# Relational graph convolution, gated residual, layer norm and ternary feed-forward

A Trainium2 kernel in raw Bass, and a series of changes to it. Each change is traced through the code, then its result is given.

SP streams 128-row weight slices into `w_stage`; ACT copies each into `w_hi`, Pool subtracts to get `w_lo`, and PE multiplies the transposed node tiles (`xt_hi`, `xt_lo`) with them, unit by unit. ACT copies the PSUM results into `evict` and SP stores them to DRAM, except where DVE adds a unit straight into `agg`. Beside these products, ACT and DVE scale gathered rows into `msg_hi` and `msg_lo`, PE sums each pair of chunks through `onehot`, and DVE adds the sums to `agg`. From late in the last unit on, PE transposes the aggregated tiles and computes the gate, while ACT, Pool and DVE form the gated residual and its layer norm for each of ten 125-row tiles. Semaphore counts, written out by hand on every engine, order all of this and the reuse of `extra`, `gath`, `agg`, `evict` and `w_stage`.

## The inputs

The reference program's inputs, by name, type and shape:

~~~text
x: float32 [1250, 1024]
src: int32 [20000]
dst: int32 [20000]
edge_type_8: int32 [20000]
L0_gnn_weight: float32 [8, 1024, 1024]
L0_gnn_root: float32 [1024, 1024]
L0_gnn_bias: float32 [1024]
L0_gnn_w_gate: float32 [2048, 1024]
L0_gnn_b_gate: float32 [1024]
L0_ffn_weight: float32 [1024, 1024]
L0_ffn_gamma: float32 [1024]
L0_ffn_beta: float32 [1024]
~~~

## The kernel

This version passes the check below. Parts that the changes do not touch are left out, as marked.

~~~python
import contextlib
from contextlib import ExitStack
import concourse.bass as bass
from concourse import mybir
F32, F32R = mybir.dt.float32, mybir.dt.float32r
F16, BF16, I32 = mybir.dt.float16, mybir.dt.bfloat16, mybir.dt.int32
ALU = mybir.AluOpType
ACT = mybir.ActivationFunctionType
AX = mybir.AxisListType
P = 128
N, D, R, E = 1250, 1024, 8, 20000
TP = 125
NT = N // TP
KT = D // P
H = 512
NH = D // H
EC = E // TP
PAIRS = (E + NT * (2 * P - 1)) // (2 * P)
CH = 2 * PAIRS
AHEAD = 4
GS = 2 * AHEAD
CHX = CH + GS
STG = 4
NB = 5
LN_EPS = 1e-5
MAGIC = 1.5 * 2.0 ** 23
assert PAIRS % AHEAD == 0 and EC % NB == 0
def build(nc, x, src, dst, etype, wall, bias, bgate, wffn, gamma, beta, out):
    ctx = ExitStack()
    with ctx:
        def sb(name, shape, dt):
            return ctx.enter_context(nc.sbuf_tensor(name, shape, dt))
        def sem(name):
            return ctx.enter_context(nc.semaphore(name))
        y_dram = [nc.dram_tensor(f"y_dram{j}", [R * N, H], F32, kind="Internal").ap() for j in range(NH)]
        rz_dram = nc.dram_tensor("rz_dram", [2 * NH * N, H], F32, kind="Internal").ap()
        agg_dram = nc.dram_tensor("agg_dram", [N, H], F32, kind="Internal").ap()
        inv_dram = nc.dram_tensor("inv_dram", [P * NT * R, 1], F32, kind="Internal").ap()
        tern_dram = nc.dram_tensor("tern_dram", [KT * P, D], BF16, kind="Internal").ap()
        y2_dram = nc.dram_tensor("y2_dram", [N, D], F32, kind="Internal").ap()
        xn_dram = nc.dram_tensor("xn_dram", [N, D], F32, kind="Internal").ap()
# ... lines 42 to 65 left out
        def bank(name):
            return ctx.enter_context(nc.psum_tensor(name, [P, H], F32))
# ... lines 68 to 74 left out
        MB = len(mb)
        big = agg[:, :, :].rearrange("p t c -> p (t c)")
        gbig = gath[:, :, :].rearrange("p s c -> p (s c)")
        T = [big[:, i * D:(i + 1) * D] for i in range(5)]
        G = [gbig[:, i * D:(i + 1) * D] for i in range(3)]
        EV = evict[:, :, :].rearrange("p s c -> p (s c)")
        X0, X1 = extra[:, 0:D], extra[:, D:2 * D]
        gslot = [gath[:, i, :] for i in range(6)] + [extra[:, i * H:(i + 1) * H] for i in range(2)]
        U_left = [extra[:, i * H:(i + 1) * H] for i in (2, 3, 0, 1)]
        s_const = sem("s_const")
        s_x = [sem(f"s_x{t}") for t in range(NT)]
        s_dve = sem("s_dve")
        xl_ready = sem("xl_ready")
        tr_ready = sem("tr_ready")
        tr_hi = sem("tr_hi")
        tr_lo = sem("tr_lo")
        sd_ready = sem("sd_ready")
        sd_done = sem("sd_done")
        s_edges = sem("s_edges")
        oh_tile = sem("oh_tile")
# ... lines 95 to 123 left out
        msg_hi_done = sem("msg_hi_done")
        msg_lo_done = sem("msg_lo_done")
        agg_mm = sem("agg_mm")
        agg_added = sem("agg_added")
        root_added = sem("root_added")
        ul_in = sem("ul_in")
        ul2_in = sem("ul2_in")
        s_bg = sem("s_bg")
        ur_out = sem("ur_out")
        w_kept = sem("w_kept")
        u_summed = sem("u_summed")
        a_in = [sem("a_in0"), sem("a_in1")]
        x_in = [sem("x_in0"), sem("x_in1")]
        z_in = [sem("z_in0"), sem("z_in1")]
        y2_out = [sem("y2_out0"), sem("y2_out1")]
        xn_out = [sem("xn_out0"), sem("xn_out1")]
        s_nm = sem("s_nm")
        th_done = sem("th_done")
        xl2_ready = sem("xl2_ready")
        base_step = sem('base_step')
        base_ready = sem("base_ready")
        s_bc = sem("s_bc")
        gate_ready = [sem("gate_ready0"), sem("gate_ready1")]
        gate_taken = sem("gate_taken")
        y2_ready = sem("y2_ready")
        n_ready = sem("n_ready")
        xn_ready = sem("xn_ready")
# ... lines 151 to 174 left out
        OHW = NB * (P + 2 * CH + CH + TP + 3 + NT * R)
        def batch_slot(s):
            at, res = s * OHW, []
            for w in (P, 2 * CH, CH, TP + 3, NT * R):
                res.append(big16[:, at:at + NB * w].rearrange("p (c w) -> p c w", c=NB))
                at += NB * w
            return res
# ... lines 182 to 185 left out
        WS = w_stage[:, :, :].rearrange("p s c -> p (s c)")
        A = [G[0], G[1]]
# ... lines 188 to 193 left out
        E_ORDER = [NT - 2, NT - 1] + list(range(NT - 2))
        exb, evb = extra[:, :].bitcast(BF16), EV.bitcast(BF16)
        Qb = [exb[:, 0:D], exb[:, D:2 * D], exb[:, 2 * D:3 * D]]
        qT = [q[:, 0:KT * TP].rearrange("p (k n) -> p k n", k=KT) for q in (exb[:, 3 * D:4 * D], evb[:, 0:D])]
        XA = T + G + [X0, X1]
        TRANSPOSE_AT = {(0, 1): 1, (1, 5): 2, (2, 3): 3, (3, 3): 4, (4, 5): 5, (5, 1): 6, (5, 5): 7, (6, 1): 8, (6, 5): 9}
        LN_GROUPS = ((0, 2), (2, 5), (5, NT))
        first_stage = [w_stage[:, 2, :], w_stage[:, 3, :], evict[:, 0, :], evict[:, 1, :]] + [w_stage[:, k, :] for k in range(STG)]
        cntt, capt, base, delta_t, cap_i, tmp10 = (sm[:, 10 * i:10 * i + 10] for i in range(6))
        one_rstd = capt
        smc = lambda i: sm[:, 60 + i:61 + i]
        nmean = amax
        asum = sb("asum", [P, 2 * KT + 7], F32)
        thr, nthr, alpha = asum[:, 2 * KT:2 * KT + 1], asum[:, 2 * KT + 1:2 * KT + 2], asum[:, 2 * KT + 2:2 * KT + 3]
        tot_s, tot_n = asum[:, 2 * KT + 3:2 * KT + 4], asum[:, 2 * KT + 4:2 * KT + 5]
        both = asum[:, 2 * KT + 3:2 * KT + 5]
# ... lines 210 to 219 left out
        LOOPS = (
# ... lines 221 to 225 left out
        ROOT_R = 17
        def stored(u):
            return (u - 1 if isinstance(u, int) and u > ROOT_R else u) * NT
        def loop(eng, iters):
            return eng.Fori(0, iters) if iters > 1 else contextlib.nullcontext(0)
        def sorts(n, s, m):
            return n == 2 and s * NT + m < EC // NB // 2
        block = ctx.enter_context(nc.Block())
        def with_pairs(n, s, m):
            pairs = LOOPS[n][3]
            if pairs is None:
                return []
            at = sum(pairs[:s * NT + m])
            return range(at, at + pairs[s * NT + m])
        def with_chunks(n, s, m):
            pairs = with_pairs(n, s, m)
            if not pairs:
                return []
            first, last = 2 * pairs[0], 2 * (pairs[-1] + 1)
            if LOOPS[n][4] == 1:
                if len(pairs) == 2:
                    first -= 1
                elif last < 2 * sum(LOOPS[n][3]):
                    last -= 1
            return range(first, last)
        def places(count):
            return PLACES.get(count, [KT - 1 - (count - 1 - q) * 6 // count for q in range(count)])
        PLACES = {5: (2, 3, 5, 6, 7)}
        def before(n):
            return sum(lp[1] * sum(lp[3]) for lp in LOOPS[:n] if lp[3] and lp[4] == LOOPS[n][4])
        def lo_half(dve, n0, t):
            for h in range(2):
                dve.wait_ge(tr_hi, n0 + h + 1)
                dst3 = (xt_lo[:, 4 * h:4 * h + 4, t * TP:(t + 1) * TP])
                hi3 = f(xt_hi[:, 4 * h:4 * h + 4, t * TP:(t + 1) * TP])
                dve.tensor_tensor(dst3, tb[h][:, 0:4 * TP].rearrange("p (k n) -> p k n", k=4), hi3,
                                  ALU.subtract).then_inc(tr_lo, 1)
        @block.sync
        def _(sp):
            def load_w(g, k):
                sp.dma_start(w_stage[:, k % STG, :], wall[g * P:(g + 1) * P, :]).then_inc(w_landed[k % STG], 16)
            def load_x(t):
                sp.dma_start(XA[t][0:TP, :], rows(x, t)).then_inc(s_x[t], 16)
            def load_first(k):
                if k >= 6:
                    sp.wait_ge(w_lo_done, k - 5)
                sp.dma_start(first_stage[k], wall[k * P:(k + 1) * P, :]).then_inc(w_first[k], 16)
            for t in range(2):
                load_x(t)
# ... lines 275 to 283 left out
            for n, (first, iters, units, _, half) in enumerate(LOOPS):
                table, t0 = ((y_dram[0], 0), (y_dram[1], 8), (rz_dram, 16))[0 if first < 8 else 1 if first < 16 else 2]
                with loop(sp, iters) as i:
                    for s in range(units):
                        u = i * units + (first + s)
                        for m in range(NT):
                            if m < KT:
                                sp.wait_ge(w_lo_done, u * KT + (KT + m - STG + 1))
                                sp.dma_start(w_stage[:, m % STG, :], wall[bass.ds(u * (KT * P) + (KT + m) * P, P), :]
                                             ).then_inc(w_landed[m % STG], 16)
                            if n == 0 and s == 0 and m == 7:
                                sp.wait_ge(tr_lo, 2 * NT)
# ... lines 296 to 299 left out
                                sp.dma_start(table[bass.ds(i * (units * N) + ((first - t0 + s) * N + m * TP), TP), :],
                                             evict[0:TP, m % 2, :]).then_inc(y_stored[m % 2], 16)
                            if (n, s, m) == (5, 0, 4):
                                sp.wait_ge(u_summed, 16)
                                for t in range(2):
                                    sp.dma_start(U_left[t][0:TP, :], rz_dram[t * TP:(t + 1) * TP, :]).then_inc(ul_in, 16)
                            if (n, s) == (5, 1) and m >= 6:
                                sp.wait_ge(w_lo_done, 21 * KT + m - 6 - STG + 1)
                                load_w(21 * KT + m - 6, m - 6)
                            if (n, s, m) == (5, 1, 8):
                                sp.wait_ge(agg_added, 2 * PAIRS + MB)
                                for t in (2, 3):
                                    sp.dma_start(U_left[t][0:TP, :], rz_dram[t * TP:(t + 1) * TP, :]).then_inc(ul2_in, 16)
                                sp.dma_start(rz_dram[N:2 * N, :].rearrange("(t p) c -> p t c", p=TP), agg[0:TP, :, :]
                                             ).then_inc(ur_out, 16)
                            if n == 1 and s == 1 and m < KT:
                                sp.wait_ge(tern_c, m + 1)
                                sp.dma_start(tern_dram[m * P:(m + 1) * P, :], tern_out[m % 2]
                                             ).then_inc(tern_st[m % 2], 16)
            for k in range(STG, KT):
                sp.wait_ge(w_lo_done, 21 * KT + k - STG + 1)
                load_w(21 * KT + k, k)
            def load_u(t):
                sp.dma_start(A[t % 2][0:TP, :].rearrange("p (u c) -> p u c", u=2), rz_v[t * TP:(t + 1) * TP, 0:2, :]
                             ).then_inc(a_in[t % 2], 16)
            sp.wait_ge(ur_out, 16)
            for t in range(NT + 2):
                s = t % 2
                if t < NT:
                    if t >= 2:
                        sp.wait_ge(base_ready, t - 1)
                        load_u(t)
                        sp.wait_ge(y2_ready, 2 * (t - 1))
                    elif t == 1:
                        sp.wait_ge(th_done, 2)
                        sp.wait_ge(tr_ready, 2 * NT + 4)
                    sp.dma_start(Xx[s][0:TP, :], rows(x, t)).then_inc(x_in[s], 16)
                if 2 <= t < NT:
                    sp.wait_ge(y2_ready, 2 * (t - 1))
                    sp.dma_start(rows(y2_dram, t - 2), Zz[s][0:TP, :]).then_inc(y2_out[s], 16)
                    sp.wait_ge(y2_out[s], 16 * (t // 2))
                    sp.wait_ge(n_ready, t - 1)
# ... lines 342 to 344 left out
                if 2 <= t < NT:
                    sp.wait_ge(xn_ready, t - 1)
                    sp.dma_start(rows(xn_dram, t - 2), Xn[s][0:TP, :]).then_inc(xn_out[s], 16)
            def load_y(v):
                if v >= 3:
                    sp.wait_ge(o_out[v % 3], 16 * (v // 3))
                sp.dma_start(Ze[v % 3][0:TP, :], rows(y2_dram, E_ORDER[v])).then_inc(ze_in[v % 3], 16)
            ternary = tern_dram.rearrange("(o p) c -> p o c", p=P)
            sp.wait_ge(base_ready, NT)
            sp.wait_ge(xl2_ready, NT)
            sp.dma_start(tern_w[1].rearrange("p o k c -> p o (k c)"), ternary[:, 4:8, :]).then_inc(s_tern, 16)
            sp.wait_ge(y2_ready, 2 * NT)
            for q in range(2):
                sp.wait_ge(y2_out[q], 16 * (NT // 2 - 1))
# ... lines 359 to 370 left out
        def _(pe):
            def transpose_tile(src_tile, n0):
                for h in range(2):
                    if n0 + h >= 2:
                        pe.wait_ge(tr_lo, n0 + h - 1)
                    for q in range(4):
                        ins = pe.transpose(tb[h][:, q * TP:(q + 1) * TP],
                                           src_tile[0:TP, (4 * h + q) * P:(4 * h + q + 1) * P], ident[0:TP, 0:TP])
                    ins.then_inc(tr_ready, 1)
            def transpose_u(t):
                for h, part in enumerate((U_left[t][0:TP, :], agg[0:TP, t, :])):
                    pe.wait_ge(tr_lo, 2 * NT + 2 * t + h - 1)
                    for q in range(4):
                        ins = pe.transpose(tb[h][:, q * TP:(q + 1) * TP], part[:, q * P:(q + 1) * P], ident[0:TP, 0:TP])
                    ins.then_inc(tr_ready, 1)
            def ranks():
                w2 = 2 * EC
                pe.wait_ge(s_const, 7)
                pe.wait_ge(oh_tile, 1)
                for q in range(NT // 2):
                    for n, tri, m in ((2 * q, ones_b, P), (2 * q + 1, low_tri, TP)):
                        if n >= 2:
                            pe.wait_ge(rank_used, n - 1)
                        pe.matmul(ab[n % 2][0:m, 0:w2], tri[:, 0:m], oh_t[:, q * w2:(q + 1) * w2], start=True, stop=True
                                  ).then_inc(rank_ready, 1)
            def chunk(c, e, pair, b):
                pe.wait_ge(msg_lo_done, c + 1)
                if e == 0:
                    pe.wait_ge(agg_added, pair + 1)
                pe.matmul(mb[b][0:TP, :], onehot[:, e, 0:TP], msg_hi[:, e, :], start=e == 0, stop=False)
                pe.matmul(mb[b][0:TP, :], onehot[:, e, 0:TP], msg_lo[:, e, :], start=False, stop=e == 1
                          ).then_inc(agg_mm, 1)
            def sort_batch(b, s):
                ohl, rhs, _, ohlow, oh80 = batches[s]
                pe.wait_ge(oh_ready, b + 1)
                for c in range(NB):
                    end = c == NB - 1
                    pe.matmul(perm_b[:, 0:2 * CH], ohl[:, c, :], rhs[:, c, :], start=False, stop=end, skip_group_check=True)
                    ins = pe.matmul(cnt_b[0:TP, 0:NT * R], ohlow[:, c, 0:TP], oh80[:, c, :], start=False, stop=end,
                                    skip_group_check=True)
                ins.then_inc(oh_used, 1)
            def products(bank_j, s, k, m):
                xh, xl = xt_hi[:, k, m * TP:(m + 1) * TP], xt_lo[:, k, m * TP:(m + 1) * TP]
                o = bank_j[0:TP, :]
                pe.matmul(o, xh, w_hi[:, s, k, :], start=k == 0, stop=False)
                pe.matmul(o, xh, w_lo[:, s, k, :], start=False, stop=False)
                return pe.matmul(o, xl, w_hi[:, s, k, :], start=False, stop=k == KT - 1)
            pe.wait_ge(s_const, 5)
            for n, (first, iters, units, pairs, half) in enumerate(LOOPS):
                with loop(pe, iters) as i:
                    for s in range(units):
                        for m in range(NT):
# ... lines 423 to 440 left out
                            for k in range(KT):
                                if m == 0:
                                    pe.wait_ge(w_lo_done, u * KT + (k + 1))
                                ins = products(yb[m % 2], s % 2, k, m)
                                if k == KT - 1:
                                    ins.then_inc(y_ready, 1)
                                for c in gaps.get(k, []):
                                    chunk(*c)
                                if n == 0 and s == 0 and (m, k) in TRANSPOSE_AT:
                                    t = TRANSPOSE_AT[m, k]
                                    pe.wait_ge(xl_ready, t + 1)
                                    transpose_tile(XA[t], 2 * t)
                            if n == 0 and (s, m) == (1, 3):
                                ranks()
                            if n == 1 and s == 1 and m < KT:
                                pe.wait_ge(tern_ready, m + 1)
                                if m >= 2:
                                    pe.wait_ge(tern_c, m - 1)
                                tbb = tb[m % 2][:, :].bitcast(BF16)
# ... lines 460 to 468 left out
                            if (n, s) == (5, 1) and m in (7, 8):
                                pe.wait_ge(ul_in, 32)
                                pe.wait_ge(agg_added, 2 * PAIRS + MB)
                                transpose_u(m - 7)
            def gate(t, j):
                pe.wait_ge(tr_lo, 2 * NT + 2 * (t + 1))
                if t >= 2:
                    pe.wait_ge(gate_taken, 2 * (t - 2) + j + 1)
                for k in range(KT):
                    if t == 0:
                        pe.wait_ge(w_lo_done, (20 + j) * KT + k + 1)
                    ins = products(gb[t % 2][j], j, k, t)
                ins.then_inc(gate_ready[j], 1)
            def transpose_a(t):
                pe.wait_ge(a_in[t % 2], 16 * (t // 2))
                transpose_tile(A[t % 2], 2 * NT + 2 * t)
            pe.wait_ge(y_free, stored(20) + 2)
            pe.wait_ge(ul2_in, 32)
            for t in (2, 3):
                transpose_u(t)
            for t, j in ((0, 0), (1, 0), (0, 1), (1, 1)):
                gate(t, j)
            for t in range(2, NT):
                gate(t, 0)
                if 2 < t < NT - 1:
                    transpose_a(t + 1)
                gate(t, 1)
            def transpose_q(t):
                pe.wait_ge(q_ready, t + 1)
                if t >= 2:
                    pe.wait_ge(qt_done, t - 1)
                else:
                    pe.wait_ge(tr_lo, 4 * NT)
                tbb = tb[t % 2][:, :].bitcast(BF16)
                for k in range(KT):
                    ins = pe.transpose(tbb[:, k * P:k * P + TP], Qb[t % 3][0:TP, k * P:(k + 1) * P], ident_b[0:TP, 0:TP])
                ins.then_inc(qt_ready, 1)
# ... lines 506 to 521 left out
        def _(act):
            def tr_half(n, t, h):
                act.wait_ge(tr_ready, n + 1)
                act.activation(xt_hi[:, 4 * h:4 * h + 4, t * TP:(t + 1) * TP],
                               tb[h][:, 0:4 * TP].rearrange("p (k n) -> p k n", k=4), ACT.Copy).then_inc(tr_hi, 1)
            def w_split_hi(landed, s, k):
                act.wait_ge(w_landed[k % STG], landed)
                act.activation(w_hi[:, s, k, :], w_stage[:, k % STG, :], ACT.Copy).then_inc(w_hi_done, 1)
            def first_hi(k):
                act.wait_ge(w_first[k], 16)
                act.activation(w_hi[:, 0, k, :], first_stage[k], ACT.Copy).then_inc(w_hi_done, 1)
            def sqrt_group(g):
                t0, t1 = LN_GROUPS[g]
                act.wait_ge(sd_ready, g + 1)
                act.activation(mv[0:TP, t0:t1, 1], mv[0:TP, t0:t1, 1], ACT.Sqrt).then_inc(sd_done, 1)
            act.sem_inc(y_free, 2)
            for k in range(3):
# ... lines 539 to 546 left out
            for n, (first, iters, units, pairs, half) in enumerate(LOOPS):
                with loop(act, iters) as i:
                    for s in range(units):
                        u = i * units + (first + s)
                        for m in range(NT):
# ... lines 552 to 559 left out
                            def next_weights():
                                if 1 <= m <= KT:
                                    k = m - 1
                                    if k == 0 and first + s > 0:
                                        act.wait_ge(y_ready, u * NT)
                                    w_split_hi(u * 32 + 16 * (k // STG + 1), (s + 1) % 2, k)
                            if not with_pairs(n, s, m):
                                next_weights()
                            for p in with_pairs(n, s, m):
                                q = before(n) + p
                                for e in range(2):
# ... lines 571 to 573 left out
                                    if half == 0:
                                        act.wait_ge(gw_landed[s6], landed)
                                        scale = w_slot[:, s6, :]
                                    else:
                                        scale = w_all[:, bass.ds(i * (2 * sum(pairs)) + (2 * q + e), 1)]
                                    act.wait_ge(agg_mm, i * (2 * sum(pairs)) + (2 * q + e + half * CH + 1))
                                    act.activation(msg_hi[:, e, :], gslot[s6], ACT.Copy, scale=scale).then_inc(msg_hi_done, 1)
                                if p == with_pairs(n, s, m)[0]:
                                    next_weights()
                            if (n, s) != (4, 1):
                                act.wait_ge(y_ready, u * NT + (m + 1))
                                if n == 0 and s == 0 and m == 0:
                                    act.wait_ge(w_lo_done, 4)
                                if n > 0 or s > 0 or m > 1:
                                    act.wait_ge(y_stored[m % 2], stored(u) * 8 + 16 * (m // 2))
                                act.activation(evict[0:TP, m % 2, :], yb[m % 2][0:TP, :], ACT.Copy).then_inc(y_free, 1)
                            if (n, s) == (5, 1) and m in (7, 8):
                                for h in range(2):
                                    tr_half(2 * NT + 2 * (m - 7) + h, m - 7, h)
                            if n == 1 and s == 1 and m < KT:
                                act.wait_ge(tern_t, m + 1)
                                if m >= 2:
                                    act.wait_ge(tern_st[m % 2], 16 * (m // 2))
                                act.activation(tern_out[m % 2], tb[m % 2][:, :].bitcast(BF16), ACT.Copy
                                               ).then_inc(tern_c, 1)
            def tanh(t):
                s = t % 2
                if t >= 2:
                    act.wait_ge(y2_ready, 2 * (t - 1))
                    act.wait_ge(a_in[s], 16 * (t // 2))
                    act.activation(Rr[s][0:TP, :], A[s][0:TP, :], ACT.Tanh).then_inc(th_done, 1)
                else:
                    act.wait_ge(ur_out, 16)
                    act.wait_ge(tr_ready, 2 * NT + 8)
                    for h, part in enumerate((U_left[t][0:TP, :], agg[0:TP, t, :])):
                        ins = act.activation(Rr[s][0:TP, h * H:(h + 1) * H], part, ACT.Tanh)
                    ins.then_inc(th_done, 1)
                act.wait_ge(th_done, t + 1)
                act.wait_ge(x_in[s], 16 * (t // 2 + 1))
                act.wait_ge(s_nm, 1)
                act.activation(A[s][0:TP, :], Xx[s][0:TP, :], ACT.Identity, bias=nmean[0:TP, t:t + 1],
                               scale=mv[0:TP, t, 1:2])
                act.activation(Xx[s][0:TP, :], Xx[s][0:TP, :], ACT.Identity, bias=nmean[0:TP, t:t + 1],
                               scale=one_rstd[0:TP, t:t + 1]).then_inc(xl2_ready, 1)
            act.wait_ge(y_ready, 20 * NT)
            for t in (2, 3):
                for h in range(2):
                    tr_half(2 * NT + 2 * t + h, t, h)
                for k in range(2 * (t - 2), 2 * (t - 1)):
                    w_split_hi(16 * (20 * 2 + k // STG + 1), 1, k)
            for k in range(4, KT):
                w_split_hi(16 * (20 * 2 + k // STG + 1), 1, k)
            for t in range(2):
                tanh(t)
            for t in range(NT):
                act.wait_ge(sd_ready, len(LN_GROUPS) + t + 1)
                act.activation(sm[0:TP, 0:1], sm[0:TP, 0:1], ACT.Sqrt).then_inc(sd_done, 1)
                if t + 2 < NT:
                    if t >= 2:
# ... lines 633 to 645 left out
        def _(dve):
            steps = [0]
            def done(ins):
                steps[0] += 1
                ins.then_inc(s_dve, 1)
                dve.wait_ge(s_dve, steps[0])
            dve.sem_inc(agg_added, MB)
            def row_stats(tile, mean_var, wait=True):
                for h in range(2):
                    done(dve.bn_stats(stats[0:TP, h, :], tile[:, h * H:(h + 1) * H]))
                done(dve.bn_aggr(mean_var, stats[0:TP, 0:2, :].rearrange("p a b -> p (a b)")))
            def normalise(t):
                dve.tensor_scalar(XA[t][0:TP, :], XA[t][0:TP, :], mv[0:TP, t, 0:1], mv[0:TP, t, 1:2], ALU.subtract, ALU.mult
                                  ).then_inc(xl_ready, 1)
            def statistics(t):
                dve.wait_ge(s_x[t], 16)
                row_stats(XA[t][0:TP, :], mv[0:TP, t, :])
            def roots(g):
                t0, t1 = LN_GROUPS[g]
                dve.tensor_scalar(mv[0:TP, t0:t1, 1], mv[0:TP, t0:t1, 1], LN_EPS, None, ALU.add).then_inc(sd_ready, 1)
                dve.wait_ge(sd_done, g + 1)
                done(dve.reciprocal(mv[0:TP, t0:t1, 1], mv[0:TP, t0:t1, 1]))
                for t in range(t0, t1):
                    normalise(t)
            def split_x(t):
                lo_half(dve, 2 * t, t)
            for t in range(2):
                statistics(t)
            roots(0)
            for step, ts in ((split_x, (0, 1)), (statistics, (2, 3, 4)), (roots, (1,)), (split_x, (2,)), (statistics, (5, 6)),
                             (split_x, (3,)), (statistics, (7, 8)), (split_x, (4,)), (statistics, (9,)), (roots, (2,)),
                             (split_x, range(5, NT))):
                for t in ts:
                    step(t)
            dve.wait_ge(s_edges, 48)
            done(dve.tensor_copy(srcf, ei[0]))
            done(dve.tensor_copy(dstf, ei[1]))
            done(dve.tensor_scalar(tile_a, dstf, float(TP), None, ALU.is_ge))
            cur, nxt = tile_a, tile_b
            for t in range(2, NT):
# ... lines 686 to 744 left out
            done(dve.tensor_copy(tile_i[0:1, :], ca[0:1, :].rearrange("o (c e) -> o c e", e=2)[:, :, 0]))
            dve.tensor_scalar(low_s[:, :], ca, float(R), None, ALU.mult).then_inc(scratch_free, 1)
            dve.wait_ge(part_out, 1)
            done(dve.tensor_scalar(thr, psums[:, 0:1], 1.0 / (D * D), None, ALU.mult))
            done(dve.tensor_scalar(thr, thr, 0.7, None, ALU.mult))
            done(dve.tensor_scalar(nthr, thr, -1.0, None, ALU.mult))
            for o in range(KT):
                dve.wait_ge(s_wf[o % 2], 16 * (KT // 2 + o // 2 + 1))
                w = T[o % 2]
                done(dve.tensor_scalar(G2b, w, nthr, None, ALU.is_lt))
                dve.scalar_tensor_tensor(tern_v[o], w, thr, G2b, ALU.is_gt, ALU.subtract).then_inc(tern_ready, 1)
                dve.wait_ge(tern_ready, o + 1)
                done(dve.scalar_tensor_tensor(G2b, w, 1.0, tern_v[o], ALU.mult, ALU.mult, accum_out=asum[:, o:o + 1]))
# ... lines 758 to 765 left out
            def bc(ap, w):
                return ap.unsqueeze(2).to_broadcast([TP, NB, w])
            def io(w):
                return iota[0:TP, 0:w].unsqueeze(1).to_broadcast([TP, NB, w])
            with dve.Fori(0, 2) as i:
                for b20 in range(EC // NB // 2):
# ... lines 772 to 780 left out
                    dve.tensor_tensor(rhs[:, :, 0:CH], eq, bc(cols(srcf), CH), ALU.mult)
                    dve.tensor_tensor(rhs[:, :, CH:2 * CH], eq, bc(cols(bfld), CH), ALU.mult).then_inc(oh_ready, 1)
            dve.wait_ge(oh_used, EC // NB + 2)
            sv = big[:, 0:4 * CH].rearrange("p (a c) -> p a c", a=4)
# ... lines 785 to 802 left out
            def split(c, at, half):
                e, s6, n = at % 2, at % GS, c + half * CH
                factor = w_slot[:, s6, :] if half == 0 else w_all[:, bass.ds(c, 1)]
                dve.wait_ge(agg_mm, n + 1)
                dve.tensor_scalar(onehot[:, e, 0:TP], iota[:, 0:TP], low_s[:, bass.ds(c, 1)], None, ALU.is_equal)
                dve.wait_ge(msg_hi_done, n + 1)
                dve.scalar_tensor_tensor(msg_lo[:, e, :], gslot[s6], factor, f(msg_hi[:, e, :]),
                                         ALU.mult, ALU.subtract).then_inc(msg_lo_done, 1)
                if half == 0:
                    dve.tensor_copy(w_all[:, bass.ds(c, 1)], w_slot[:, s6, :]).then_inc(w_kept, 1)
            def add(p, at, half):
                v = dve.value_load(tile_i[0:1, bass.ds(p, 1)], min_val=0, max_val=NT - 1)
                dve.wait_ge(agg_mm, 2 * p + (2 * half * PAIRS + 4))
                dve.wait_ge(agg_added, p + (half * PAIRS + MB))
                acc = agg[0:TP, bass.ds(v, 1), :]
                dve.tensor_tensor(acc, acc, mb[at % MB][0:TP, :].unsqueeze(1), ALU.add).then_inc(agg_added, 1)
            def edges(first, last, half):
                def step(p, at):
                    for e in range(2):
                        split(2 * p + (2 + e), 2 * at + 2 + e, half)
                    add(p, at, half)
                n = (last - first - (last == PAIRS)) // AHEAD
                if n > 1:
                    with dve.Fori(0, n) as i:
                        for j in range(AHEAD):
                            step(i * AHEAD + (first + j), first + j)
                    first += n * AHEAD
                for p in range(first, last):
                    if p + 1 < PAIRS:
                        step(p, p)
                    else:
                        add(p, p, half)
            dve.wait_ge(idx_ready, 2)
            for half in range(NH):
# ... lines 837 to 844 left out
                for m in range(NT):
                    edges(at, at + pairs_c1[NT + m], 1)
                    at += pairs_c1[NT + m]
                    dve.wait_ge(y_ready, ROOT_R * NT + m + 1)
                    dve.wait_ge(agg_added, PAIRS + at + MB)
                    dve.tensor_tensor(agg[0:TP, m, :], yb[m % 2][0:TP, :], agg[0:TP, m, :], ALU.add).then_inc(root_added, 1)
                    dve.wait_ge(root_added, m + 1)
                edges(at, PAIRS, 1)
            done(dve.tensor_tensor(nmean[0:TP, :], mv[0:TP, :, 0], mv[0:TP, :, 1], ALU.mult))
            done(dve.tensor_scalar(one_rstd[0:TP, :], mv[0:TP, :, 1], 1.0, None, ALU.add))
            dve.tensor_scalar(nmean[0:TP, :], nmean[0:TP, :], -1.0, None, ALU.mult).then_inc(s_nm, 1)
            for t in range(4):
                lo_half(dve, 2 * NT + 2 * t, t)
            mvt = sm[0:TP, 2:4]
            for t in range(NT):
                s = t % 2
                r, z, xn = (b[s][0:TP, :] for b in (Rr, Zz, Xn))
                dve.wait_ge(base_ready, t + 1)
                for j in range(NH):
                    zj, rj = (b[:, j * H:(j + 1) * H] for b in (z, r))
                    dve.wait_ge(gate_ready[j], t + 1)
                    dve.tensor_tensor(rj, gb[t % 2][j][0:TP, :], rj, ALU.mult).then_inc(gate_taken, 1)
                    dve.wait_ge(gate_taken, 2 * t + j + 1)
                    dve.tensor_tensor(zj, zj, rj, ALU.add).then_inc(y2_ready, 1)
                    dve.wait_ge(y2_ready, 2 * t + j + 1)
                    done(dve.bn_stats(stats[0:TP, j, :], zj))
                done(dve.bn_aggr(mvt, stats[0:TP, 0:2, :].rearrange("p a b -> p (a b)")))
                done(dve.tensor_scalar(sm[0:TP, 1:2], mvt[:, 1:2], LN_EPS, LN_EPS, ALU.add, ALU.mult))
                dve.tensor_tensor(sm[0:TP, 0:1], sm[0:TP, 1:2], mvt[:, 1:2], ALU.add).then_inc(sd_ready, 1)
                if t >= 2:
                    dve.wait_ge(xn_out[s], 16 * (t // 2))
                else:
                    dve.wait_ge(s_bc, 32)
                dve.scalar_tensor_tensor(xn, z, mvt[:, 0:1], X0[0:TP, :], ALU.subtract, ALU.mult).then_inc(n_ready, 1)
                dve.wait_ge(sd_done, len(LN_GROUPS) + t + 1)
                done(dve.reciprocal(sm[0:TP, 0:1], sm[0:TP, 0:1]))
                dve.wait_ge(n_ready, t + 1)
                dve.scalar_tensor_tensor(xn, xn, sm[0:TP, 0:1], X1[0:TP, :], ALU.mult, ALU.add).then_inc(xn_ready, 1)
                dve.wait_ge(xn_ready, t + 1)
                dve.tensor_reduce(amax[0:TP, t:t + 1], xn, AX.X, ALU.max, apply_absolute_value=True).then_inc(xn_maxed, 1)
                if 2 <= t < NT - 2:
                    lo_half(dve, 2 * NT + 2 * (t + 2), t + 2)
            dve.wait_ge(xn_maxed, NT)
            dve.tensor_reduce(gmx[0:TP, :], amax[0:TP, :], AX.X, ALU.max).then_inc(gm_in, 1)
# ... lines 889 to 917 left out
        def _(pool):
# ... lines 919 to 928 left out
            pool.sem_inc(agg_mm, 2)
            def w_split_lo(done_hi, s, k):
                pool.wait_ge(w_hi_done, done_hi)
                pool.tensor_tensor(w_lo[:, s, k, :], w_stage[:, k % STG, :], f(w_hi[:, s, k, :]), ALU.subtract
                                   ).then_inc(w_lo_done, 1)
            for k in range(KT):
                pool.wait_ge(w_hi_done, k + 1)
                pool.tensor_tensor(w_lo[:, 0, k, :], first_stage[k], f(w_hi[:, 0, k, :]), ALU.subtract).then_inc(w_lo_done, 1)
            def triangles():
                pool.wait_ge(tr_lo, 2 * NT)
                pool.memset(ones_b, 1.0)
                pool.memset(low_tri, 1.0).then_inc(s_const, 1)
                pool.wait_ge(s_const, 6)
                pool.affine_select(out=low_tri, in_=low_tri, compare_op=ALU.is_gt, fill=0.0, base=0,
                                   pattern=[[1, 128]], channel_multiplier=-1).then_inc(s_const, 1)
            def load_ffn(o):
                if o >= 2:
                    pool.wait_ge(wf_used, o - 1)
                if o >= KT:
                    pool.wait_ge(scratch_free, 1)
                pool.dma_start(T[o % 2], wffn[(o % KT) * P:(o % KT + 1) * P, :]).then_inc(s_wf[o % 2], 16)
            def part_sum(n):
                pool.wait_ge(part_in, n + 1)
                pool.partition_all_reduce(psums[:, 0:2], both, P, bass.bass_isa.ReduceOp.add).then_inc(part_out, 1)
# ... lines 953 to 965 left out
            def set_agg(half):
                pool.dma_start(agg[0:TP, :, :], bias[half * H:(half + 1) * H].unsqueeze(0).unsqueeze(0).to_broadcast([TP, NT, H])
                               ).then_inc(agg_set, 16)
# ... lines 969 to 1019 left out
            for k in range(KT):
                w_split_lo(21 * KT + k + 1, 1, k)
            for q in range(2):
                pool.wait_ge(y_stored[q], 8 * stored(20))
            pool.dma_start(EV[0:TP, :], bgate.unsqueeze(0).to_broadcast([TP, D])).then_inc(s_bg, 16)
            pool.wait_ge(agg_added, 2 * PAIRS + MB)
            pool.wait_ge(th_done, 2)
            pool.wait_ge(tr_ready, 2 * NT + 8)
            for ap, dest in ((gamma, X0), (beta, X1)):
                pool.dma_start(dest[0:TP, :], ap.unsqueeze(0).to_broadcast([TP, D])).then_inc(s_bc, 16)
            for t in range(NT):
                s = t % 2
                a, xx, r, z = (b[s][0:TP, :] for b in (A, Xx, Rr, Zz))
                pool.wait_ge(xl2_ready, t + 1)
                pool.tensor_tensor(r, r, a, ALU.subtract)
                if t == 0:
                    pool.wait_ge(s_bg, 16)
                pool.wait_ge(z_in[s], 16 * (t // 2 + 1))
                pool.tensor_tensor(z, z, EV[0:TP, :], ALU.add).then_inc(base_step, 1)
                pool.wait_ge(base_step, 2 * t + 1)
                pool.tensor_tensor(z, z, r, ALU.mult).then_inc(base_step, 1)
                pool.wait_ge(base_step, 2 * t + 2)
                pool.tensor_tensor(z, z, xx, ALU.add).then_inc(base_ready, 1)
            pool.wait_ge(gm_in, 1)
            pool.partition_all_reduce(gms[0:TP, :], gmx[0:TP, :], TP, bass.bass_isa.ReduceOp.max).then_inc(gm_out, 1)
def kernel(**inputs):
    import numpy as np
    from concourse import bacc
    from concourse.bass_utils import run_bass_kernel_spmd
    a = {k: np.asarray(v) for k, v in inputs.items()}
    rel, root, wg = a["L0_gnn_weight"], a["L0_gnn_root"], a["L0_gnn_w_gate"]
    mats = [(rel[r], j) for j in range(NH) for r in range(R)]
    mats += [(m, j) for m in (root, wg[D:], wg[:D]) for j in range(NH)]
    wall = np.concatenate([m[:, j * H:(j + 1) * H] for m, j in mats], axis=0)
    arrays = {
        "x": a["x"], "src": a["src"], "dst": a["dst"], "edge_type": a["edge_type_8"], "weights": wall,
        "bias": a["L0_gnn_bias"], "b_gate": a["L0_gnn_b_gate"], "ffn_weight": a["L0_ffn_weight"],
        "ffn_gamma": a["L0_ffn_gamma"], "ffn_beta": a["L0_ffn_beta"],
    }
    arrays = {k: np.ascontiguousarray(v) for k, v in arrays.items()}
    nc = bacc.Bacc("TRN2", target_bir_lowering=False, num_devices=1)
    args = [nc.dram_tensor(f"in_{k}", v.shape, mybir.dt.from_np(v.dtype), kind="ExternalInput").ap()
            for k, v in arrays.items()]
    args.append(nc.dram_tensor("out_y", (N, D), F32, kind="ExternalOutput").ap())
    build(nc, *args)
    r = run_bass_kernel_spmd(nc, [{f"in_{k}": v for k, v in arrays.items()}], core_ids=[0])
    return r.results[0]["out_y"]
~~~

## The check

Each version is built for the chip and then run in the instruction-level simulator with its race detector on. The run must end, and the outputs must be finite and agree with the reference within bounds. A version can fail by a data race (a PSUM bank conflict among them), a semaphore race, a deadlock, NaN or inf, wrong values, a read of memory that it has not written, or a refusal by the build. The simulator fills memory that was never written with NaN and refuses most reads of bytes that still belong to an earlier tile.

## Change 1, to the kernel above

This one passes the check and is taken as given; some later changes start from it.

~~~diff
--- before.py
+++ after.py
@@ -140,7 +140,6 @@
         s_nm = sem("s_nm")
         th_done = sem("th_done")
         xl2_ready = sem("xl2_ready")
-        base_step = sem('base_step')
         base_ready = sem("base_ready")
         s_bc = sem("s_bc")
         gate_ready = [sem("gate_ready0"), sem("gate_ready1")]
@@ -200,7 +199,6 @@
         LN_GROUPS = ((0, 2), (2, 5), (5, NT))
         first_stage = [w_stage[:, 2, :], w_stage[:, 3, :], evict[:, 0, :], evict[:, 1, :]] + [w_stage[:, k, :] for k in range(STG)]
         cntt, capt, base, delta_t, cap_i, tmp10 = (sm[:, 10 * i:10 * i + 10] for i in range(6))
-        one_rstd = capt
         smc = lambda i: sm[:, 60 + i:61 + i]
         nmean = amax
         asum = sb("asum", [P, 2 * KT + 7], F32)
@@ -303,9 +301,6 @@
                                 sp.wait_ge(u_summed, 16)
                                 for t in range(2):
                                     sp.dma_start(U_left[t][0:TP, :], rz_dram[t * TP:(t + 1) * TP, :]).then_inc(ul_in, 16)
-                            if (n, s) == (5, 1) and m >= 6:
-                                sp.wait_ge(w_lo_done, 21 * KT + m - 6 - STG + 1)
-                                load_w(21 * KT + m - 6, m - 6)
                             if (n, s, m) == (5, 1, 8):
                                 sp.wait_ge(agg_added, 2 * PAIRS + MB)
                                 for t in (2, 3):
@@ -316,7 +311,7 @@
                                 sp.wait_ge(tern_c, m + 1)
                                 sp.dma_start(tern_dram[m * P:(m + 1) * P, :], tern_out[m % 2]
                                              ).then_inc(tern_st[m % 2], 16)
-            for k in range(STG, KT):
+            for k in range(KT):
                 sp.wait_ge(w_lo_done, 21 * KT + k - STG + 1)
                 load_w(21 * KT + k, k)
             def load_u(t):
@@ -450,7 +445,7 @@
                                     t = TRANSPOSE_AT[m, k]
                                     pe.wait_ge(xl_ready, t + 1)
                                     transpose_tile(XA[t], 2 * t)
-                            if n == 0 and (s, m) == (1, 3):
+                            if n == 0 and (s, m) == (1, 1):
                                 ranks()
                             if n == 1 and s == 1 and m < KT:
                                 pe.wait_ge(tern_ready, m + 1)
@@ -596,6 +591,9 @@
                                     act.wait_ge(tern_st[m % 2], 16 * (m // 2))
                                 act.activation(tern_out[m % 2], tb[m % 2][:, :].bitcast(BF16), ACT.Copy
                                                ).then_inc(tern_c, 1)
+            act.wait_ge(y_ready, 20 * NT)
+            for k in range(KT):
+                w_split_hi(16 * (20 * 2 + k // STG + 1), 1, k)
             def tanh(t):
                 s = t % 2
                 if t >= 2:
@@ -612,17 +610,10 @@
                 act.wait_ge(x_in[s], 16 * (t // 2 + 1))
                 act.wait_ge(s_nm, 1)
                 act.activation(A[s][0:TP, :], Xx[s][0:TP, :], ACT.Identity, bias=nmean[0:TP, t:t + 1],
-                               scale=mv[0:TP, t, 1:2])
-                act.activation(Xx[s][0:TP, :], Xx[s][0:TP, :], ACT.Identity, bias=nmean[0:TP, t:t + 1],
-                               scale=one_rstd[0:TP, t:t + 1]).then_inc(xl2_ready, 1)
-            act.wait_ge(y_ready, 20 * NT)
+                               scale=mv[0:TP, t, 1:2]).then_inc(xl2_ready, 1)
             for t in (2, 3):
                 for h in range(2):
                     tr_half(2 * NT + 2 * t + h, t, h)
-                for k in range(2 * (t - 2), 2 * (t - 1)):
-                    w_split_hi(16 * (20 * 2 + k // STG + 1), 1, k)
-            for k in range(4, KT):
-                w_split_hi(16 * (20 * 2 + k // STG + 1), 1, k)
             for t in range(2):
                 tanh(t)
             for t in range(NT):
@@ -851,21 +842,21 @@
                     dve.wait_ge(root_added, m + 1)
                 edges(at, PAIRS, 1)
             done(dve.tensor_tensor(nmean[0:TP, :], mv[0:TP, :, 0], mv[0:TP, :, 1], ALU.mult))
-            done(dve.tensor_scalar(one_rstd[0:TP, :], mv[0:TP, :, 1], 1.0, None, ALU.add))
             dve.tensor_scalar(nmean[0:TP, :], nmean[0:TP, :], -1.0, None, ALU.mult).then_inc(s_nm, 1)
             for t in range(4):
                 lo_half(dve, 2 * NT + 2 * t, t)
             mvt = sm[0:TP, 2:4]
             for t in range(NT):
                 s = t % 2
-                r, z, xn = (b[s][0:TP, :] for b in (Rr, Zz, Xn))
+                r, xx, z, xn = (b[s][0:TP, :] for b in (Rr, Xx, Zz, Xn))
                 dve.wait_ge(base_ready, t + 1)
                 for j in range(NH):
-                    zj, rj = (b[:, j * H:(j + 1) * H] for b in (z, r))
+                    zj, rj, xj = (b[:, j * H:(j + 1) * H] for b in (z, r, xx))
                     dve.wait_ge(gate_ready[j], t + 1)
-                    dve.tensor_tensor(rj, gb[t % 2][j][0:TP, :], rj, ALU.mult).then_inc(gate_taken, 1)
+                    dve.tensor_tensor(zj, gb[t % 2][j][0:TP, :], zj, ALU.add).then_inc(gate_taken, 1)
                     dve.wait_ge(gate_taken, 2 * t + j + 1)
-                    dve.tensor_tensor(zj, zj, rj, ALU.add).then_inc(y2_ready, 1)
+                    done(dve.tensor_tensor(zj, zj, rj, ALU.mult))
+                    dve.tensor_tensor(zj, zj, xj, ALU.add).then_inc(y2_ready, 1)
                     dve.wait_ge(y2_ready, 2 * t + j + 1)
                     done(dve.bn_stats(stats[0:TP, j, :], zj))
                 done(dve.bn_aggr(mvt, stats[0:TP, 0:2, :].rearrange("p a b -> p (a b)")))
@@ -1032,14 +1023,11 @@
                 a, xx, r, z = (b[s][0:TP, :] for b in (A, Xx, Rr, Zz))
                 pool.wait_ge(xl2_ready, t + 1)
                 pool.tensor_tensor(r, r, a, ALU.subtract)
+                pool.tensor_tensor(xx, xx, a, ALU.add)
                 if t == 0:
                     pool.wait_ge(s_bg, 16)
                 pool.wait_ge(z_in[s], 16 * (t // 2 + 1))
-                pool.tensor_tensor(z, z, EV[0:TP, :], ALU.add).then_inc(base_step, 1)
-                pool.wait_ge(base_step, 2 * t + 1)
-                pool.tensor_tensor(z, z, r, ALU.mult).then_inc(base_step, 1)
-                pool.wait_ge(base_step, 2 * t + 2)
-                pool.tensor_tensor(z, z, xx, ALU.add).then_inc(base_ready, 1)
+                pool.tensor_tensor(z, z, EV[0:TP, :], ALU.add).then_inc(base_ready, 1)
             pool.wait_ge(gm_in, 1)
             pool.partition_all_reduce(gms[0:TP, :], gmx[0:TP, :], TP, bass.bass_isa.ReduceOp.max).then_inc(gm_out, 1)
 def kernel(**inputs):
~~~

## Change 2, on top of change 1

~~~diff
--- before.py
+++ after.py
@@ -577,8 +577,6 @@
                                     next_weights()
                             if (n, s) != (4, 1):
                                 act.wait_ge(y_ready, u * NT + (m + 1))
-                                if n == 0 and s == 0 and m == 0:
-                                    act.wait_ge(w_lo_done, 4)
                                 if n > 0 or s > 0 or m > 1:
                                     act.wait_ge(y_stored[m % 2], stored(u) * 8 + 16 * (m // 2))
                                 act.activation(evict[0:TP, m % 2, :], yb[m % 2][0:TP, :], ACT.Copy).then_inc(y_free, 1)
@@ -602,7 +600,6 @@
                     act.activation(Rr[s][0:TP, :], A[s][0:TP, :], ACT.Tanh).then_inc(th_done, 1)
                 else:
                     act.wait_ge(ur_out, 16)
-                    act.wait_ge(tr_ready, 2 * NT + 8)
                     for h, part in enumerate((U_left[t][0:TP, :], agg[0:TP, t, :])):
                         ins = act.activation(Rr[s][0:TP, h * H:(h + 1) * H], part, ACT.Tanh)
                     ins.then_inc(th_done, 1)
~~~

The change removes ACT's w_lo_done wait before its first copy into evict, and its tr_ready wait in tanh for tiles 0 and 1. Two things are to be checked: whether Pool has finished reading first_stage[2] and first_stage[3] before ACT writes evict, and whether PE's transposes through 2 * NT + 8 are complete before tanh(0) and tanh(1) write Rr and A.

`first_stage[2]` and `first_stage[3]` are `evict[:, 0, :]` and `evict[:, 1, :]`. Pool reads them in its third and fourth splits, which bring `w_lo_done` to 3 and 4. ACT's first copy into `evict` still waits for `y_ready` at 1. PE posts that on the last product of tile 0, and at `m == 0` it has waited for `w_lo_done` at k + 1, so for 8 at k = 7. A count of 8 includes both of Pool's reads, so every copy into `evict` comes behind them.

PE posts `tr_ready` once per half tile: 20 for the ten input tiles and then 8 for the four `transpose_u` calls, together 28, which is `2 * NT + 8`. Ahead of `tanh(0)` in ACT's program stand four `tr_half` calls for t in (2, 3). Each waits for n + 1, and the last has n = 20 + 6 + 1 = 27. The Trainium skill's page "TensorE: Matmul & The Clock Gate" says matmuls complete in program order, and a transpose is one. ACT has thus waited for all 28 before `tanh(0)` and `tanh(1)` write `Rr` and `A`.

Verdict: it passes the check.

Result: the version passed the check.

## Change 3, on top of change 1

~~~diff
--- before.py
+++ after.py
@@ -658,16 +658,11 @@
                 done(dve.reciprocal(mv[0:TP, t0:t1, 1], mv[0:TP, t0:t1, 1]))
                 for t in range(t0, t1):
                     normalise(t)
-            def split_x(t):
+                if g == 0:
+                    for t in range(2):
+                        lo_half(dve, 2 * t, t)
+            for t in range(2, NT):
                 lo_half(dve, 2 * t, t)
-            for t in range(2):
-                statistics(t)
-            roots(0)
-            for step, ts in ((split_x, (0, 1)), (statistics, (2, 3, 4)), (roots, (1,)), (split_x, (2,)), (statistics, (5, 6)),
-                             (split_x, (3,)), (statistics, (7, 8)), (split_x, (4,)), (statistics, (9,)), (roots, (2,)),
-                             (split_x, range(5, NT))):
-                for t in ts:
-                    step(t)
             dve.wait_ge(s_edges, 48)
             done(dve.tensor_copy(srcf, ei[0]))
             done(dve.tensor_copy(dstf, ei[1]))
@@ -866,8 +861,9 @@
                     dve.wait_ge(xn_out[s], 16 * (t // 2))
                 else:
                     dve.wait_ge(s_bc, 32)
+                    dve.wait_ge(tr_ready, 2 * NT + 8)
                 dve.scalar_tensor_tensor(xn, z, mvt[:, 0:1], X0[0:TP, :], ALU.subtract, ALU.mult).then_inc(n_ready, 1)
-                dve.wait_ge(sd_done, len(LN_GROUPS) + t + 1)
+                dve.wait_ge(sd_done, t + 3)
                 done(dve.reciprocal(sm[0:TP, 0:1], sm[0:TP, 0:1]))
                 dve.wait_ge(n_ready, t + 1)
                 dve.scalar_tensor_tensor(xn, xn, sm[0:TP, 0:1], X1[0:TP, :], ALU.mult, ALU.add).then_inc(xn_ready, 1)
@@ -923,8 +919,7 @@
                 pool.tensor_tensor(w_lo[:, s, k, :], w_stage[:, k % STG, :], f(w_hi[:, s, k, :]), ALU.subtract
                                    ).then_inc(w_lo_done, 1)
             for k in range(KT):
-                pool.wait_ge(w_hi_done, k + 1)
-                pool.tensor_tensor(w_lo[:, 0, k, :], first_stage[k], f(w_hi[:, 0, k, :]), ALU.subtract).then_inc(w_lo_done, 1)
+                w_split_lo(k + 1, 0, k)
             def triangles():
                 pool.wait_ge(tr_lo, 2 * NT)
                 pool.memset(ones_b, 1.0)
~~~

The change rewrites DVE's opening sequence, splits the first weights through w_split_lo, lowers an sd_done threshold to t + 3, and adds a tr_ready wait. Two things are to be checked: whether every XA tile passes through statistics, roots and normalise so that xl_ready reaches PE's counts, and whether w_split_lo reads the w_stage slot holding the rows from which w_hi[:, 0, k, :] was made.

`xl_ready` is posted in `normalise`, which only `roots` calls. The diff deletes `roots(0)` and the step table, and the first two `lo_half` calls now sit inside `roots` under `if g == 0:`. What DVE runs in their place is `for t in range(2, NT):` with `lo_half`. No tile passes through `statistics` or `normalise`, so PE's wait for `xl_ready` at 2 before tile 1 cannot be met, and DVE would stand at `tr_hi` 5.

Pool meets trouble sooner. ACT makes `w_hi[:, 0, 0, :]` from `first_stage[0]`, which is `w_stage[:, 2, :]`. The call `w_split_lo(1, 0, 0)` reads `w_stage[:, k % STG, :]`, slot 0. That slot is `first_stage[4]`, filled by `load_first(4)` and signalled on `w_first[4]`.

The one wait in that call is for `w_hi_done` at 1, which follows the load of slot 2. No wait puts a write of slot 0 ahead of the read. This read needs one load and one ACT conversion and nothing from DVE, whereas a deadlock shows only when every engine has stopped. Pool therefore reads an unfilled part of `w_stage` first.

Verdict: it reads memory that it has not written, or goes out of bounds.

Result: the version read memory that it had not written, or went out of bounds.

~~~text
RuntimeError: Attempt to read data for sbuf tensor w_stage (id: 10) accessed memory that's uninitialized
~~~

## Change 4, on top of change 1

~~~diff
--- before.py
+++ after.py
@@ -1015,17 +1015,16 @@
             pool.dma_start(EV[0:TP, :], bgate.unsqueeze(0).to_broadcast([TP, D])).then_inc(s_bg, 16)
             pool.wait_ge(agg_added, 2 * PAIRS + MB)
             pool.wait_ge(th_done, 2)
-            pool.wait_ge(tr_ready, 2 * NT + 8)
+            pool.wait_ge(tr_ready, 2 * NT + 4)
             for ap, dest in ((gamma, X0), (beta, X1)):
                 pool.dma_start(dest[0:TP, :], ap.unsqueeze(0).to_broadcast([TP, D])).then_inc(s_bc, 16)
+            pool.wait_ge(s_bg, 16)
             for t in range(NT):
                 s = t % 2
                 a, xx, r, z = (b[s][0:TP, :] for b in (A, Xx, Rr, Zz))
                 pool.wait_ge(xl2_ready, t + 1)
                 pool.tensor_tensor(r, r, a, ALU.subtract)
                 pool.tensor_tensor(xx, xx, a, ALU.add)
-                if t == 0:
-                    pool.wait_ge(s_bg, 16)
                 pool.wait_ge(z_in[s], 16 * (t // 2 + 1))
                 pool.tensor_tensor(z, z, EV[0:TP, :], ALU.add).then_inc(base_ready, 1)
             pool.wait_ge(gm_in, 1)
~~~

The change lowers Pool's tr_ready threshold before the gamma and beta loads to 2 * NT + 4, and moves the s_bg wait ahead of the tile loop. Two things are to be checked: whether the remaining waits order PE's transposes of U_left[2] and U_left[3] before gamma lands in X0, and whether s_bg can reach 16 before Pool enters the loop.

`U_left[2]` and `U_left[3]` are `extra[:, 0:H]` and `extra[:, H:2 * H]`, the two halves of `X0`. PE reads them in `transpose_u(2)` and `transpose_u(3)`, which raise `tr_ready` from 24 to 28. Before the gamma load Pool still waits for `th_done` at 2. ACT posts `th_done` once in `tanh(0)` and once in `tanh(1)`, each behind `act.wait_ge(tr_ready, 2 * NT + 8)`, a wait for 28. PE's transposes complete in program order, so `th_done` at 2 stands behind both of these transposes. In `X1` lie `U_left[0]` and `U_left[1]`: their transposes are counted by 24, and ACT's reads by `th_done`.

`s_bg` is posted by Pool's own load of `bgate` into `EV`, issued after both `y_stored` counts reach 8 * 190 = 1520 and ahead of the `agg_added` wait. The Trainium skill's page "DMA: Bandwidth & Descriptors" says DMA engines do not wait on semaphores, so the 16 arrives without anything from the tile loop. The add that reads `EV` still comes after the wait for all ten tiles.

Verdict: it passes the check.

Result: the version passed the check.

## Change 5, on top of change 4

~~~diff
--- before.py
+++ after.py
@@ -80,7 +80,7 @@
         EV = evict[:, :, :].rearrange("p s c -> p (s c)")
         X0, X1 = extra[:, 0:D], extra[:, D:2 * D]
         gslot = [gath[:, i, :] for i in range(6)] + [extra[:, i * H:(i + 1) * H] for i in range(2)]
-        U_left = [extra[:, i * H:(i + 1) * H] for i in (2, 3, 0, 1)]
+        U_left = [extra[:, D + i * H:D + (i + 1) * H] for i in range(2)]
         s_const = sem("s_const")
         s_x = [sem(f"s_x{t}") for t in range(NT)]
         s_dve = sem("s_dve")
@@ -127,8 +127,8 @@
         agg_added = sem("agg_added")
         root_added = sem("root_added")
         ul_in = sem("ul_in")
-        ul2_in = sem("ul2_in")
         s_bg = sem("s_bg")
+        up_in = sem("up_in")
         ur_out = sem("ur_out")
         w_kept = sem("w_kept")
         u_summed = sem("u_summed")
@@ -303,8 +303,6 @@
                                     sp.dma_start(U_left[t][0:TP, :], rz_dram[t * TP:(t + 1) * TP, :]).then_inc(ul_in, 16)
                             if (n, s, m) == (5, 1, 8):
                                 sp.wait_ge(agg_added, 2 * PAIRS + MB)
-                                for t in (2, 3):
-                                    sp.dma_start(U_left[t][0:TP, :], rz_dram[t * TP:(t + 1) * TP, :]).then_inc(ul2_in, 16)
                                 sp.dma_start(rz_dram[N:2 * N, :].rearrange("(t p) c -> p t c", p=TP), agg[0:TP, :, :]
                                              ).then_inc(ur_out, 16)
                             if n == 1 and s == 1 and m < KT:
@@ -318,6 +316,10 @@
                 sp.dma_start(A[t % 2][0:TP, :].rearrange("p (u c) -> p u c", u=2), rz_v[t * TP:(t + 1) * TP, 0:2, :]
                              ).then_inc(a_in[t % 2], 16)
             sp.wait_ge(ur_out, 16)
+            sp.wait_ge(w_lo_done, 22 * KT)
+            for t in (2, 3):
+                sp.dma_start(Xn[t % 2][0:TP, :].rearrange("p (u c) -> p u c", u=2), rz_v[t * TP:(t + 1) * TP, 0:2, :]
+                             ).then_inc(up_in, 16)
             for t in range(NT + 2):
                 s = t % 2
                 if t < NT:
@@ -475,14 +477,16 @@
                     ins = products(gb[t % 2][j], j, k, t)
                 ins.then_inc(gate_ready[j], 1)
             def transpose_a(t):
-                pe.wait_ge(a_in[t % 2], 16 * (t // 2))
-                transpose_tile(A[t % 2], 2 * NT + 2 * t)
+                if t < 4:
+                    pe.wait_ge(up_in, 32)
+                else:
+                    pe.wait_ge(a_in[t % 2], 16 * (t // 2))
+                transpose_tile((Xn if t < 4 else A)[t % 2], 2 * NT + 2 * t)
             pe.wait_ge(y_free, stored(20) + 2)
-            pe.wait_ge(ul2_in, 32)
-            for t in (2, 3):
-                transpose_u(t)
             for t, j in ((0, 0), (1, 0), (0, 1), (1, 1)):
                 gate(t, j)
+            transpose_a(2)
+            transpose_a(3)
             for t in range(2, NT):
                 gate(t, 0)
                 if 2 < t < NT - 1:
@@ -602,7 +606,6 @@
                     act.activation(Rr[s][0:TP, :], A[s][0:TP, :], ACT.Tanh).then_inc(th_done, 1)
                 else:
                     act.wait_ge(ur_out, 16)
-                    act.wait_ge(tr_ready, 2 * NT + 8)
                     for h, part in enumerate((U_left[t][0:TP, :], agg[0:TP, t, :])):
                         ins = act.activation(Rr[s][0:TP, h * H:(h + 1) * H], part, ACT.Tanh)
                     ins.then_inc(th_done, 1)
@@ -611,6 +614,8 @@
                 act.wait_ge(s_nm, 1)
                 act.activation(A[s][0:TP, :], Xx[s][0:TP, :], ACT.Identity, bias=nmean[0:TP, t:t + 1],
                                scale=mv[0:TP, t, 1:2]).then_inc(xl2_ready, 1)
+            for t in range(2):
+                tanh(t)
             for t in (2, 3):
                 for h in range(2):
                     tr_half(2 * NT + 2 * t + h, t, h)
~~~

The change loads tiles 2 and 3 into Xn under up_in, transposes them after the first gates, shrinks U_left to two slots, and adds tanh calls before tr_half. Two things are to be checked: whether tanh(0) and tanh(1) run once each, matching th_done and xl2_ready counts, and whether both Xn slots are free when loaded and unmodified until PE has transposed them.

The new loop `for t in range(2):` with `tanh(t)` stands ahead of the `tr_half` calls, and the older loop of the same text still stands behind them. Each call posts `th_done` and `xl2_ready` once, so the first pass takes both to 2. Pool's gamma and beta loads wait for `agg_added`, for `th_done` at 2 and for `tr_ready` at 24, which the transposes of (5, 1) supply. From then on beta may land in `X1`.

ACT passes the `tr_half` calls once `transpose_a(2)` and `transpose_a(3)` are done, and calls `tanh(0)` again. That reads `U_left[0]`, now `extra[:, D:D + H]`, the first half of `X1`. Its only wait is `ur_out` at 16, met in the first pass; ACT's path here has no wait on `s_bc`. The extra `xl2_ready` counts are a second fault, posted only after this read.

SP loads `Xn` behind `w_lo_done` at 22 * 8 = 176, and DVE's first write of `xn` follows `lo_half` calls that need `tr_hi` 28, hence PE's transposes. An unordered pair is the beta load and the repeated read of `extra`.

Verdict: it fails with a data race.

Result: the version failed with a data race.

~~~text
RaceCondition: Single-core race (core 0)
READ(extra) without proper synchronization with prior op WRITE(extra) that updates s_bc to 32, but this READ only waited on s_bc >= 0. The prior op is SDMA packets on SWDGE queue 0 (qPoolDynamic) engines 0,1,2,3,4,5,6,7,8,9,10,11,12,13,14,15 (#567 on engine 0).
Prior Instruction I-16320 :  PL DMACopy out=[dt.float32@extra_set+1024:[[2048, 125], [1, 1024]]] in=[dt.float32@in_ffn_beta_set:[[0, 125], [1, 1024]]] queue=qPoolDynamic mode=Copy oob_is_err=True cce_op=AluOpType.bypass single_packet=False ant_dge_precooked=False  update:S[s_bc]+=16
Current Instruction I-10213 : ACT Activation wait:S[ur_out]>=16 out=[dt.float32@agg_set+1024:[[5120, 125], [1, 512]]] in=[dt.float32@extra_set+1024:[[2048, 125], [1, 512]], 0, 1, 0] func=ActivationFunctionType.Tanh 
~~~
